# A change to a kernel

A Trainium2 kernel in raw Bass. Each change is traced through the code before it is run; then its result is given, and at the end why.

## The inputs

From the reference program:

~~~python
kernel_name = 'mk_xattn_ffn_d2_seqx_r4_1ad2f1'
~~~

The reference program's inputs, by name, type and shape:

~~~text
x: float32 [32, 256, 256]
ctx_768: float32 [32, 77, 192]
L0_xattn_Wq: float32 [256, 1024]
L0_xattn_Wk: float32 [192, 1024]
L0_xattn_Wv: float32 [192, 1024]
L0_xattn_Wo: float32 [1024, 256]
L0_xattn_bo: float32 [256]
L0_ffn_w_gate: int32 [768, 256]
L0_ffn_w_up: int32 [768, 256]
L0_ffn_w_down: int32 [256, 768]
L1_xattn_Wq: float32 [256, 1024]
L1_xattn_Wk: float32 [192, 1024]
L1_xattn_Wv: float32 [192, 1024]
L1_xattn_Wo: float32 [1024, 256]
L1_xattn_bo: float32 [256]
L1_ffn_rhs: float32 [256, 256]
~~~

## The kernel

This version passes the check below. Parts that the changes do not touch are left out, as marked.

~~~python
from contextlib import ExitStack
import numpy as np
import concourse.bass as bass
from concourse import mybir
ALU = mybir.AluOpType
ACT = mybir.ActivationFunctionType
F32 = mybir.dt.float32
F32R = mybir.dt.float32r
F16 = mybir.dt.float16
I32 = mybir.dt.int32
AX_X = mybir.AxisListType.X
P = 128
HEADS, DH = 16, 64
UNITS = 4
HPU = HEADS // UNITS
PPU = HPU // 2
EPS = 1e-5
INT8_MAX = 127.0
MAGIC = 1.5 * 2.0 ** 23
def xattn_ffn_kernel(nc, x, ctx, wq0, wk0, wv0, wo0, bo0, w_gate, w_up, w_down,
                     wq1, wk1, wv1, wo1, bo1, rhs, out):
    B, NQ, D = x.shape
    NK, DC = ctx.shape[1], ctx.shape[2]
    INNER = HEADS * DH
    HID = w_gate.shape[0]
    QT = NQ // P
    KT = D // P
    MT = INNER // P
    HC = HID // P
# ... lines 30 to 36 left out
    NB = 2 * B
    G_SCALE = 0.5 / INT8_MAX
    W_UP = 64.0
    Q_DOWN, O_DOWN = DH ** -0.5 / W_UP, 1.0 / W_UP
# ... lines 41 to 44 left out
    with stack:
        def sb(name, shape, dt, where=stack):
            return where.enter_context(nc.sbuf_tensor(name, shape, dt))
        def sem(name):
            return stack.enter_context(nc.semaphore(name))
# ... lines 50 to 60 left out
        bo_b = [sb(f"bo_b{l}", [P, D], F32) for l in range(2)]
# ... lines 62 to 67 left out
        x_in, xn = (x_pair[:, i, :].rearrange("p (t d) -> p t d", d=D) for i in range(2))
        st1 = sb("st1", [P, QT, 6], F32)
        mv1 = sb("mv1", [P, QT, 2], F32)
        ve1 = sb("ve1", [P, QT], F32)
        rs1 = sb("rs1", [P, QT], F32)
        psum = stack.enter_context(nc.psum_tensor("psum", [P, 8, 512], F32))
# ... lines 74 to 107 left out
        s_x = sem("s_x")
        s_st, s_mv, s_ve, s_rs, s_xn = (sem(f"s_{a}") for a in ("st", "mv", "ve", "rs", "xn"))
# ... lines 110 to 518 left out
        late_raw = sb("late_raw", [P, len(late_items), INNER], F32)
        x_res = sb("x_res", [P, QT, D], F32)
        xT_h = sb("xT_h", [P, KT, NQ], F16)
# ... lines 522 to 530 stand in the diff
        pr = sb("pr", [P, QT, HPU, NK], F32)
        p16 = [sb(f"p16_{i}", [P, QT, 2, HPU, P], F16) for i in range(2)]
        pT = [sb(f"pT_{i}", [P, 2 * HPU, NQ], F16) for i in range(2)]
        oT_h = sb("oT_h", [P, PPU, NQ], F16)
        oT_l = sb("oT_l", [P, PPU, NQ], F16)
        x1 = sb("x1", [P, QT, D], F32)
        st2 = sb("st2", [P, QT, 6], F32)
        mv2 = sb("mv2", [P, QT, 2], F32)
        rs2 = sb("rs2", [P, QT], F32)
        ve2 = sb("ve2", [P, QT], F32)
        x2 = sb("x2", [P, QT, D], F32)
# ... lines 542 to 546 left out
        hT_h = sb("hT_h", [P, HC, NQ], F16)
        hT_l = sb("hT_l", [P, HC, NQ], F16)
        am = sb("am", [P, QT], F32)
# ... lines 550 to 556 stand in the diff
        y = sb("y", [P, QT, D], F32)
# ... lines 558 to 564 stand in the diff
        s_vb = [sem(f"s_vb{g}") for g in range(2)]
        s_xr = sem("s_xr")
        s_y = sem("s_y")
        s_xt, s_xh, s_xl = sem("s_xt"), sem("s_xh"), sem("s_xl")
        s_q, s_qh, s_ql = sem("s_q"), sem("s_qh"), sem("s_ql")
        s_s, s_m = sem("s_s"), sem("s_m")
        s_e = sem("s_e")
        s_r, s_p = sem("s_r"), sem("s_p")
        s_ph, s_pl = sem("s_ph"), sem("s_pl")
        s_pgo = sem("s_pgo")
        s_pt = [sem(f"s_pt{i}") for i in range(2)]
        s_pv, s_oh, s_ol = sem("s_pv"), sem("s_oh"), sem("s_ol")
# ... lines 577 to 586 stand in the diff
        s_kz = sem("s_kz")
        x_src = [x.rearrange("b (t p) d -> b p t d", p=P), mid_d.rearrange("b (t p) d -> b p t d", p=P)]
        y_dst = [mid_d.rearrange("b (t p) d -> b p t d", p=P), out.rearrange("b (t p) d -> b p t d", p=P)]
        def as_f16(bank):
            return bank[:, 0, :].bitcast(F16).rearrange("p (k q) -> p k q", q=NQ)
        def batch_of(ap, b):
# ... lines 593 to 612 stand in the diff
                    if l2 == 0:
                        out.append(("down", 1))
# ... lines 615 to 624 stand in the diff
                return s_x2l, h
            if kind == "turned_q":
                return s_qe, h - 1 - B
            if kind == "gu":
                return s_hf, HC * (h - 1 if k == 0 else h - 2) + k + 1
# ... lines 630 to 661 stand in the diff
            @block.sync
            def _(sp):
                def load_keys(g, at, l):
                    for a in range(2):
                        sp.dma_start(kb[g][a * DH:(a + 1) * DH, :, :, a * NK:(a + 1) * NK].rearrange(
                            "p r m k -> p (r m) k"),
                            keys_d[l][a * DH:(a + 1) * DH, g, :, bass.ds(at, NK)]).then_inc(s_kb[g], 16)
                def load_values(g, at, l):
# ... lines 670 to 683 stand in the diff
                    return e if isinstance(e, int) else sp.snap(e)
                def load_late():
                    for k, item in enumerate(late_items):
                        d, src = late_raw[:, k, :], item[0]
                        if len(src.shape) == 3:
# ... lines 689 to 697 stand in the diff
                    if l0 is not None:
# ... lines 699 to 713 stand in the diff
                            load_keys(1, at_own, l0)
                            if l1 is not None:
                                sp.wait_ge(s_pv, n - 2)
                            load_values(0, at_own, l0)
                        if l0 is not None and u == 2:
                            if ln is not None:
                                sp.wait_ge(s_s, n + 2)
                                load_keys(0, at_next, ln)
# ... lines 722 to 730 stand in the diff
                            if l1 is not None:
                                sp.wait_ge(s_x1, h)
                            load_x(x_res[:, :, :], s_xr, b_own, l0)
                        if like == 0 and u == 3:
                            load_late()
                        if (u == 3 and l2 == 0) or (u == 2 and l2 == 1):
                            sp.wait_ge(*((s_yd, QT * (h - 1)) if l2 == 0 else (s_yq, h - 1 - B)))
# ... lines 738 to 741 left out
            def _(pe):
                def turn(dst, src):
                    for k in range(KT):
                        for t in range(QT):
                            last = pe.transpose(dst[:, k, t * P:(t + 1) * P], src[:, t, k * P:(k + 1) * P],
                                                (ident if src.dtype == F32 else ident16)[:, :])
                    return last
# ... lines 749 to 761 stand in the diff
                def queries(u, l, o):
                    for a in range(PPU):
                        w = slice((u * PPU + a) * P, (u * PPU + a + 1) * P)
                        terms = [(ww, xx, k) for k in range(KT) for ww, xx in
                                 ((wq_h[l], xT_h), (wq_h[l], xT_l), (wq_l[l], xT_h))]
                        for q, (ww, xx, k) in enumerate(terms):
                            last = pe.matmul(o[:, a, :], ww[:, k, w], xx[:, k, :], start=(q == 0),
                                             stop=(q == len(terms) - 1))
                    last.then_inc(s_q, 1)
# ... lines 771 to 795 left out
                def gate_up(c, o):
                    for a, w in ((0, wgT), (1, wuT)):
                        terms = [(k, xx) for k in range(KT) for xx in (x2T_h, x2T_l)]
                        for q, (k, xx) in enumerate(terms):
                            last = pe.matmul(o[:, a, :], w[:, k, c * P:(c + 1) * P], xx[:, k, :], start=(q == 0),
                                             stop=(q == len(terms) - 1))
                    last.then_inc(s_g, 1)
                def down(t, o):
                    terms = [(c, hh) for c in range(HC) for hh in (hT_h, hT_l)]
                    for q, (c, hh) in enumerate(terms):
                        last = pe.matmul(o[:, 0, :], hh[:, c, t * P:(t + 1) * P], wdT[:, c, :], start=(q == 0),
                                         stop=(q == len(terms) - 1))
                    last.then_inc(s_d, 1)
                def quantised(t, o):
                    for k in range(KT):
                        last = pe.matmul(o[:, 0, :], qiT[:, k, t * P:(t + 1) * P], rhs_q[:, k, :], start=(k == 0),
                                         stop=(k == KT - 1))
                    last.then_inc(s_a1, 1)
                pe.wait_ge(s_xn, QT)
# ... lines 815 to 826 stand in the diff
                    for u in range(UNITS):
                        two, three = (l0 if u >= d else l1 for d in (2, 3))
# ... lines 829 to 865 stand in the diff
                            pe.wait_ge(s_x2l, h)
                            gate_up(0, bank("gu", 0))
                bodies(pe, body)
            @block.scalar
            def _(act):
                def high(dst, src, scale=1.0):
# ... lines 872 to 880 stand in the diff
                    def tanh_gate(c, b):
                        act.wait_ge(s_g, HC * b + c + 1)
                        act.activation(th[:, c % 2, :], bank("gu", c)[:, 0, :], ACT.Tanh,
                                       scale=G_SCALE).then_inc(s_th, 1)
                    def high_hidden(c):
                        act.wait_ge(s_hf, HC * (h - 2) + c + 1)
                        high(hT_h[:, c, :], hf[:, c % 2, :]).then_inc(s_hh, 1)
# ... lines 888 to 894 stand in the diff
                        if l0 is not None:
                            if l1 is not None or u >= 2:
                                act.wait_ge(s_p, QT * (n + u - 1))
                            act.wait_ge(s_m, n + u + 1)
# ... lines 899 to 934 stand in the diff
                            act.activation(hi, late_raw[:, u, :], ACT.Copy, scale=scale).then_inc(s_lh, 1)
                bodies(act, body)
            @block.vector
# ... lines 938 to 962 stand in the diff
                    def hidden(c):
                        k = HC * (h - 2) + c
                        o = RG[gu0] if c == 0 else bank("gu", c)
                        dve.wait_ge(s_th, k + 1)
                        dve.scalar_tensor_tensor(out=sg[:, c % 2, :], in0=th[:, c % 2, :], scalar=1.0,
                                                 in1=o[:, 0, :], op0=ALU.add, op1=ALU.mult).then_inc(s_sg, 1)
                        dve.wait_ge(s_sg, k + 1)
                        if c >= 2:
                            dve.wait_ge(s_hl, k - 1)
                        dve.scalar_tensor_tensor(out=hf[:, c % 2, :], in0=o[:, 1, :], scalar=HID_SCALE,
                                                 in1=sg[:, c % 2, :], op0=ALU.mult, op1=ALU.mult).then_inc(s_hf, 1)
                    def out_rows(t):
                        dve.wait_ge(s_d, QT * (h - 2) + t + 1)
                        dve.wait_ge(s_yx, h - 1)
                        dve.scalar_tensor_tensor(out=y[:, t, :], in0=bank("down", t)[:, 0, :], scalar=FFN_SCALE,
                                                 in1=y[:, t, :], op0=ALU.mult, op1=ALU.add).then_inc(s_yd, 1)
                    def descale(t):
                        dve.wait_ge(s_a1, QT * (h - 2 - B) + t + 1)
# ... lines 981 to 1066 stand in the diff
                        if l1 == 0 and u == 3:
                            dve.wait_ge(s_x2h, h)
# ... lines 1069 to 1074 stand in the diff
                            dve.scalar_tensor_tensor(out=lo, in0=late_raw[:, u, :], scalar=scale,
                                                     in1=hi, op0=ALU.mult,
                                                     op1=ALU.subtract).then_inc(s_ll, 1)
                bodies(dve, body)
            @block.gpsimd
            def _(pool):
                for t in kb:
# ... lines 1082 to 1134 stand in the diff
        'L1_xattn_Wo', 'L1_xattn_bo', 'L1_ffn_rhs']
_OUTS = [((32, 256, 256), 'float32')]
def kernel(**inputs):
# ... lines 1138 to 1143 left out
    for name in _INS:
        a = _np.ascontiguousarray(inputs[name])
        arrays[f"in_{name}_dram"] = a
        args.append(nc.dram_tensor(f"in_{name}_dram", a.shape, _mybir.dt.from_np(a.dtype), kind="ExternalInput").ap())
    for i, (shape, dtype) in enumerate(_OUTS):
        dt = _mybir.dt.from_np(_np.dtype(dtype))
        args.append(nc.dram_tensor(f"out_{i}_dram", shape, dt, kind="ExternalOutput").ap())
# ... lines 1151 to 1153 left out
~~~

## The check

Each version is built for the chip and then run in the instruction-level simulator with its race detector on. The run must end, and the outputs must be finite and agree with the reference within bounds. A version can fail by a data race, a semaphore race, a deadlock, NaN or inf, wrong values, a read of memory that it has not written, or a refusal by the build. The simulator fills memory that was never written with NaN and refuses most reads of bytes that still belong to an earlier tile.

## Change 1, to the kernel above

~~~diff
--- before.py
+++ after.py
@@ -522,9 +522,9 @@
         xT_l = sb("xT_l", [P, KT, NQ], F16)
         kb = [sb(f"kb{g}", [P, 2, HALF, 2 * NK], F16) for g in range(2)]
         vb = [sb(f"vb{g}", [NK, 2, 2 * HPU * DH], F16) for g in range(2)]
-        qT_h = sb("qT_h", [P, PPU, NQ], F16)
-        qT_l = sb("qT_l", [P, PPU, NQ], F16)
-        nmax = sb("nmax", [P, QT, HPU], F32)
+        qT_h = [sb(f"qT_h{i}", [P, PPU, NQ], F16) for i in range(2)]
+        qT_l = [sb(f"qT_l{i}", [P, PPU, NQ], F16) for i in range(2)]
+        nmax = [sb(f"nmax{i}", [P, QT, HPU], F32) for i in range(2)]
         ex = [sb(f"ex{i}", [P, QT, HPU, NK], F32) for i in range(2)]
         den = [sb(f"den{i}", [P, QT, HPU], F32) for i in range(2)]
         rden = [sb(f"rden{i}", [P, QT, HPU], F32) for i in range(2)]
@@ -550,7 +550,6 @@
         lsc = sb("lsc", [P, QT], F32)
         linv = sb("linv", [P, QT], F32)
         q_a = sb("q_a", [P, QT, D], F32)
-        q_b = sb("q_b", [P, QT, D], F32)
         q_i = sb("q_i", [P, QT, D], F16)
         qiT = sb("qiT", [P, KT, NQ], F16)
         ya = sb("ya", [P, QT, D], F32)
@@ -558,7 +557,7 @@
         SC = psum[:, 0:2, 0:HPU * NK]
         OV = psum[:, 4, :].rearrange("p (a q) -> p a q", q=NQ)
         OA = psum[:, 5, :].rearrange("p (t d) -> p t d", d=D)
-        RG = [psum[:, 6 + i, :].rearrange("p (a q) -> p a q", q=NQ) for i in range(2)]
+        RG = [psum[:, i, :].rearrange("p (a q) -> p a q", q=NQ) for i in (6, 7, 2, 3)]
         s_late = sem("s_late")
         s_lh, s_ll = sem("s_lh"), sem("s_ll")
         s_kb = [sem(f"s_kb{g}") for g in range(2)]
@@ -577,10 +576,12 @@
         s_oa = sem("s_oa")
         s_xb, s_x1 = sem("s_xb"), sem("s_x1")
         s_st2, s_mv2, s_ve2, s_rs2, s_x2 = (sem(f"s_{a}") for a in ("st2", "mv2", "ve2", "rs2", "x2"))
+        s_xgo, s_x2go = sem("s_xgo"), sem("s_x2go")
+        s_stgo, s_st2go = sem("s_stgo"), sem("s_st2go")
         s_xt2, s_x2h, s_x2l = sem("s_xt2"), sem("s_x2h"), sem("s_x2l")
         s_g, s_th, s_sg, s_hf, s_hh, s_hl = (sem(f"s_{a}") for a in ("g", "th", "sg", "hf", "hh", "hl"))
         s_d, s_yd = sem("s_d"), sem("s_yd")
-        s_am, s_ls, s_li, s_qa, s_qb, s_qi = (sem(f"s_{a}") for a in ("am", "ls", "li", "qa", "qb", "qi"))
+        s_am, s_ls, s_li, s_qa, s_qi = (sem(f"s_{a}") for a in ("am", "ls", "li", "qa", "qi"))
         s_yx, s_yq = sem("s_yx"), sem("s_yq")
         s_qt, s_qe = sem("s_qt"), sem("s_qe")
         s_a1, s_ya = sem("s_a1"), sem("s_ya")
@@ -593,20 +594,22 @@
             return ap[bass.ds(b, 1)].rearrange("o p t d -> (o p) t d")
         def layer_of(g):
             return None if g < 0 or g >= NB else g // B
-        def uses(l2, l1, l0, ln):
+        def uses(l2, l1, l0, ln, lnn):
             out = []
             for u in range(UNITS):
-                if l0 is not None and (u < UNITS - 1 or ln is not None):
+                if l0 is not None and (u < 2 or ln is not None):
                     out.append(("q", u))
                 if l2 == 0:
-                    out += [[("gu", 1), ("gu", 2)], [("gu", 3), ("gu", 4)], [], [("down", 0)]][u]
-                if l2 == 1:
-                    out += [[], [("turned_q", 0), ("down", 0), ("down", 1)], [], []][u]
-                if u == 2:
+                    out += [[("gu", 1), ("gu", 2)], [("gu", 3)], [("gu", 5)], [("down", 0)]][u]
+                if l2 == 1 and u == 0:
+                    out.append(("turned_q", 0))
+                if u == 1:
                     if l0 is not None and ln is not None:
                         out.append(("turned_x", 0))
                     if l2 == 0:
-                        out.append(("gu", 5))
+                        out.append(("gu", 4))
+                    if l2 == 1:
+                        out += [("down", 0), ("down", 1)]
                 if u == 3:
                     if l1 == 0:
                         out.append(("turned_x2", 0))
@@ -615,10 +618,10 @@
                     if l1 == 0:
                         out.append(("gu", 0))
             return out
-        def released(use, h, l2, l1):
+        def released(use, h, l2):
             kind, k = use
             if kind == "q":
-                return s_ql, UNITS * h + k + 2
+                return s_ql, UNITS * h + k + 3
             if kind == "turned_x":
                 return s_xl, h + 2
             if kind == "turned_x2":
@@ -630,32 +633,36 @@
             if l2 == 0:
                 return s_yd, QT * (h - 2) + k + 1
             return s_ya, QT * (h - 2 - B) + k + 1
-        kinds, gu0 = {}, None
-        ring = [(("turned_x", 0), -1), (("q", UNITS - 1), -1)]
-        place = 0
+        kinds, gu0, place = {}, None, 1
+        last_use = [(("q", 2), -1), (("q", 3), -1), (("turned_x", 0), -1), None]
         for h in range(NB + 2):
-            ls = tuple(layer_of(h + d) for d in (-2, -1, 0, 1))
-            plan, here = {}, []
-            for q, use in enumerate(uses(*ls)):
-                before = (ring + here)[-2]
-                plan[use] = ((place + q) % 2, before)
-                here.append((use, 0))
-            place += len(here)
-            ring = [(use, d - 1) for use, d in (ring + here)[-2:]]
+            ls = tuple(layer_of(h + d) for d in (-2, -1, 0, 1, 2))
+            plan = {}
+            for use in uses(*ls):
+                if use[0] == "q":
+                    where = use[1] % 2
+                else:
+                    where = 2 + place % 2
+                    place += 1
+                before = last_use[where]
+                plan[use] = (where, before and (before[0], before[1] - h))
+                last_use[where] = (use, h)
             kinds[h] = (ls, plan, gu0)
             gu0 = plan[("gu", 0)][0] if ("gu", 0) in plan else None
-        for loop in (range(3, B - 1), range(B + 3, NB - 1)):
-            assert all(kinds[h] == kinds[loop[0]] for h in loop)
+        LOOPS = ((3, B - 2), (B + 3, NB - 2))
+        for first, last in LOOPS:
+            assert all(kinds[h] == kinds[first] for h in range(first, last))
         def bodies(eng, body):
             def one(h, like):
                 ls, plan, gu0 = kinds[like]
                 body(h, plan, like, gu0, *ls)
-            for first, last in ((3, B - 1), (B + 3, NB - 1)):
+            for first, last in LOOPS:
                 for h in range(first - 3, first):
                     one(h, h)
                 with eng.Fori(first, last) as h:
                     one(h, first)
                 one(last, last)
+                one(last + 1, last + 1)
             one(NB, NB)
             one(NB + 1, NB + 1)
         with nc.Block() as block:
@@ -670,14 +677,13 @@
                     src = vals_d[l].rearrange("r k c -> k r c")[bass.ds(at, NK), :,
                                                                g * 2 * HPU * DH:(g + 1) * 2 * HPU * DH]
                     sp.dma_start(vb[g][:, :, :], src).then_inc(s_vb[g], 16)
-                def turn_probabilities(n, i, p_free):
-                    for t in range(QT):
-                        if t == 0 and p_free is not None:
-                            sp.wait_ge(s_pv, p_free)
-                        sp.wait_ge(s_pl, QT * n + t + 1)
-                        sp.sem_inc(s_pgo, 1)
-                        sp.dma_start_transpose(pT[i][:, :, t * P:(t + 1) * P],
-                                               p16[i][:, t, :, :, :].rearrange("p r h k -> p (r h k)")).then_inc(s_pt[i], 16)
+                def turn_probabilities(n, i, t, p_free):
+                    if p_free is not None:
+                        sp.wait_ge(s_pv, p_free)
+                    sp.wait_ge(s_pl, QT * n + t + 1)
+                    sp.sem_inc(s_pgo, 1)
+                    sp.dma_start_transpose(pT[i][:, :, t * P:(t + 1) * P],
+                                           p16[i][:, t, :, :, :].rearrange("p r h k -> p (r h k)")).then_inc(s_pt[i], 16)
                 def load_x(dst, s, b, l):
                     sp.dma_start(dst, batch_of(x_src[l], b)).then_inc(s, 16)
                 def ready(e):
@@ -689,9 +695,11 @@
                             d = d.rearrange("p (t d) -> p t d", d=D)
                         sp.dma_start(d, src).then_inc(s_late, 16)
                 sp.sem_inc(s_y, 16)
+                sp.wait_ge(s_xn, QT)
+                load_x(x_in[:, :, :], s_x, 1, 0)
                 sp.wait_ge(s_kz, 4)
                 load_keys(0, 0, 0)
-                def body(h, plan, like, gu0, l2, l1, l0, ln):
+                def body(h, plan, like, gu0, l2, l1, l0, ln, lnn):
                     n = UNITS * h
                     if l2 is not None:
                         b_out = ready(h - 2 - l2 * B)
@@ -699,15 +707,14 @@
                         b_own = ready(h - l0 * B)
                         at_own = ready((h - l0 * B) * NK)
                     if ln is not None:
-                        b_next = ready(h + 1 - ln * B)
                         at_next = ready((h + 1 - ln * B) * NK)
+                    if lnn is not None:
+                        b_far = ready(h + 2 - lnn * B)
                     for u in range(UNITS):
-                        if l0 is not None and ln is not None:
-                            if u == 0:
-                                if ln == 1:
-                                    sp.wait_ge(s_y, 16 * (h + 3 - B))
-                                sp.wait_ge(s_xn, QT * (h + 1))
-                                load_x(x_in[:, :, :], s_x, b_next, ln)
+                        one = l0 if u >= 1 else l1
+                        p_free = n + u - 2 if l1 is not None or u == UNITS - 1 else None
+                        if one is not None:
+                            turn_probabilities(n + u - 1, (u - 1) % 2, 0, p_free)
                         if l0 is not None and u == 0:
                             if l1 is not None:
                                 sp.wait_ge(s_s, n)
@@ -722,9 +729,13 @@
                             if l1 is not None:
                                 sp.wait_ge(s_pv, n)
                             load_values(1, at_own, l0)
-                        if (l0 if u >= 1 else l1) is not None:
-                            turn_probabilities(n + u - 1, (u - 1) % 2,
-                                               n + u - 2 if l1 is not None or u == UNITS - 1 else None)
+                        if one is not None:
+                            turn_probabilities(n + u - 1, (u - 1) % 2, 1, None)
+                        if lnn is not None and u == 1:
+                            if lnn == 1:
+                                sp.wait_ge(s_y, 16 * (h + 4 - B))
+                            sp.wait_ge(s_xn, QT * (h + 2))
+                            load_x(x_in[:, :, :], s_x, b_far, lnn)
                         if u == 3 and l0 is not None:
                             if l0 == 1:
                                 sp.wait_ge(s_y, 16 * (h + 2 - B))
@@ -749,13 +760,14 @@
                 def scores(n, u, k_need):
                     pe.wait_ge(s_ql, n + 1)
                     pe.wait_ge(s_kb[u // 2], k_need)
+                    i = u % 2
                     for t in range(QT):
                         if not (isinstance(n, int) and n == 0):
                             pe.wait_ge(s_e, QT * (n - 1) + t + 1)
                         for a in range(PPU):
                             o = SC[:, t, a * 2 * NK:(a + 1) * 2 * NK]
                             ts = slice(t * P, (t + 1) * P)
-                            for q, (w, part) in enumerate(((qT_h, 0), (qT_h, 1), (qT_l, 0))):
+                            for q, (w, part) in enumerate(((qT_h[i], 0), (qT_h[i], 1), (qT_l[i], 0))):
                                 last = pe.matmul(o, w[:, a, ts], kb[u // 2][:, part, u % 2 * PPU + a, :], start=(q == 0),
                                                  stop=(q == 2))
                     last.then_inc(s_s, 1)
@@ -812,15 +824,18 @@
                                          stop=(k == KT - 1))
                     last.then_inc(s_a1, 1)
                 pe.wait_ge(s_xn, QT)
-                turn(RG[0], xn).then_inc(s_xt, 1)
+                turn(RG[2], xn).then_inc(s_xt, 1)
                 pe.wait_ge(s_xl, 1)
-                queries(0, 0, RG[1])
-                def body(h, plan, like, gu0, l2, l1, l0, ln):
+                queries(0, 0, RG[0])
+                queries(1, 0, RG[1])
+                def body(h, plan, like, gu0, l2, l1, l0, ln, lnn):
                     n = UNITS * h
                     def bank(*use):
-                        where, (before, d) = plan[use]
-                        ls = kinds[like + d][0] if like + d >= 0 else (None, None, None, 0)
-                        pe.wait_ge(*released(before, h + d, ls[0], ls[1]))
+                        where, before = plan[use]
+                        if before is not None:
+                            d = before[1]
+                            l2_then = kinds[like + d][0][0] if like + d >= 0 else None
+                            pe.wait_ge(*released(before[0], h + d, l2_then))
                         return RG[where]
                     if like == B - 1:
                         pe.wait_ge(s_ll, len(late_items))
@@ -829,37 +844,38 @@
                         if l0 is not None:
                             scores(n + u, u, 32 * (h + 1))
                         if ("q", u) in plan:
-                            if u == UNITS - 1:
+                            if u == 2:
                                 pe.wait_ge(s_xl, h + 2)
-                            queries((u + 1) % UNITS, l0 if u < UNITS - 1 else ln, bank("q", u))
+                            queries((u + 2) % UNITS, l0 if u < 2 else ln, bank("q", u))
+                        if l2 == 0 and u == 2:
+                            gate_up(5, bank("gu", 5))
                         if three is not None:
                             if u == 3 and l1 is not None:
                                 pe.wait_ge(s_x1, h)
                             project(n + u - 3, (u - 3) % UNITS, three)
                         if l2 == 0 and u < 2:
-                            gate_up(2 * u + 1, bank("gu", 2 * u + 1))
-                        if ("turned_x", 0) in plan and u == 2:
+                            gate_up((1, 3)[u], bank("gu", (1, 3)[u]))
+                        if ("turned_x", 0) in plan and u == 1:
                             pe.wait_ge(s_xn, QT * (h + 2))
                             turn(bank("turned_x", 0), xn).then_inc(s_xt, 1)
                         if two is not None:
                             weigh_values(n + u - 2, (u - 2) % UNITS, 16 * (h if u < 2 else h + 1),
                                          32 * (2 * h + (u - 2) // 2 + 1))
-                        if l2 == 0 and u == 3:
-                            pe.wait_ge(s_hl, HC * (h - 1))
-                            down(0, bank("down", 0))
-                        if l2 == 1 and u == 1:
+                        if l2 == 0 and u < 2:
+                            gate_up((2, 4)[u], bank("gu", (2, 4)[u]))
+                        if l2 == 1 and u == 0:
                             pe.wait_ge(s_qi, h - 1 - B)
                             turn(as_f16(bank("turned_q", 0)), q_i).then_inc(s_qt, 1)
-                        if l1 == 0 and u == 3:
-                            pe.wait_ge(s_x2, QT * h)
-                            turn(bank("turned_x2", 0), x2).then_inc(s_xt2, 1)
-                        if l2 == 0 and u < 3:
-                            c = (2, 4, 5)[u]
-                            gate_up(c, bank("gu", c))
                         if l2 == 1 and u == 1:
                             pe.wait_ge(s_qe, h - 1 - B)
                             for t in range(QT):
                                 quantised(t, bank("down", t))
+                        if l2 == 0 and u == 3:
+                            pe.wait_ge(s_hl, HC * (h - 1))
+                            down(0, bank("down", 0))
+                        if l1 == 0 and u == 3:
+                            pe.wait_ge(s_x2, QT * h)
+                            turn(bank("turned_x2", 0), x2).then_inc(s_xt2, 1)
                         if l2 == 0 and u == 3:
                             down(1, bank("down", 1))
                         if l1 == 0 and u == 3:
@@ -871,10 +887,11 @@
                 def high(dst, src, scale=1.0):
                     return act.activation(dst, src, ACT.Copy, scale=scale)
                 act.wait_ge(s_xt, 1)
-                high(xT_h[:, :, :], RG[0]).then_inc(s_xh, 1)
-                act.wait_ge(s_q, 1)
-                high(qT_h[:, :, :], RG[1], Q_DOWN).then_inc(s_qh, 1)
-                def body(h, plan, like, gu0, l2, l1, l0, ln):
+                high(xT_h[:, :, :], RG[2]).then_inc(s_xh, 1)
+                for i in range(2):
+                    act.wait_ge(s_q, i + 1)
+                    high(qT_h[i][:, :, :], RG[i], Q_DOWN).then_inc(s_qh, 1)
+                def body(h, plan, like, gu0, l2, l1, l0, ln, lnn):
                     n = UNITS * h
                     def bank(*use):
                         return RG[plan[use][0]]
@@ -888,7 +905,7 @@
                     def exponentials(i, t):
                         for b in range(HPU):
                             last = act.activation(ex[i][:, t, b, :], SC[:, t, b * NK:(b + 1) * NK], ACT.Exp,
-                                                  bias=nmax[:, t, b:b + 1], accum_out=den[i][:, t, b:b + 1])
+                                                  bias=nmax[i][:, t, b:b + 1], accum_out=den[i][:, t, b:b + 1])
                         last.then_inc(s_e, 1)
                     for u in range(UNITS):
                         two = l0 if u >= 2 else l1
@@ -899,36 +916,34 @@
                             exponentials(u % 2, 0)
                         if l2 == 0:
                             high_hidden((0, 2, 4, 5)[u])
-                        if l2 == 1 and u == 1:
-                            act.wait_ge(s_qb, h - 1 - B)
-                            act.activation(q_i[:, :, :], q_b[:, :, :], ACT.Copy, bias=-MAGIC).then_inc(s_qi, 1)
-                        if ("q", u) in plan:
-                            act.wait_ge(s_q, n + u + 2)
-                            high(qT_h[:, :, :], bank("q", u), Q_DOWN).then_inc(s_qh, 1)
+                        if l2 == 0 and u == 2:
+                            tanh_gate(5, h - 2)
+                        if ("turned_x", 0) in plan and u == 1:
+                            act.wait_ge(s_xt, h + 2)
+                            high(xT_h[:, :, :], bank("turned_x", 0)).then_inc(s_xh, 1)
                         if l0 is not None:
                             exponentials(u % 2, 1)
                         if l2 == 0 and u < 2:
-                            tanh_gate(2 * u + 1, h - 2)
-                        if ("turned_x", 0) in plan and u == 2:
-                            act.wait_ge(s_xt, h + 2)
-                            high(xT_h[:, :, :], bank("turned_x", 0)).then_inc(s_xh, 1)
+                            tanh_gate((1, 3)[u], h - 2)
+                        if ("q", u) in plan:
+                            act.wait_ge(s_q, n + u + 3)
+                            high(qT_h[u % 2][:, :, :], bank("q", u), Q_DOWN).then_inc(s_qh, 1)
                         if two is not None:
                             act.wait_ge(s_pv, n + u - 1)
                             high(oT_h[:, :, :], OV).then_inc(s_oh, 1)
+                        if l2 == 0 and u < 2:
+                            high_hidden((1, 3)[u])
+                            tanh_gate((2, 4)[u], h - 2)
                         if l1 == 0 and u == 3:
                             act.wait_ge(s_xt2, h)
                             high(x2T_h[:, :, :], bank("turned_x2", 0)).then_inc(s_x2h, 1)
-                        if l2 == 0 and u < 2:
-                            high_hidden(2 * u + 1)
-                        if l2 == 1 and u == 0:
-                            act.wait_ge(s_li, h - 1 - B)
+                        if l1 == 0 and u == 3:
+                            tanh_gate(0, h - 1)
+                        if l1 == 1 and u == 3:
+                            act.wait_ge(s_li, h - B)
                             for t in range(QT):
                                 act.activation(q_a[:, t, :], x2[:, t, :], ACT.Copy, scale=linv[:, t:t + 1],
                                                bias=MAGIC).then_inc(s_qa, 1)
-                        if l2 == 0 and u < 3:
-                            tanh_gate((2, 4, 5)[u], h - 2)
-                        if l1 == 0 and u == 3:
-                            tanh_gate(0, h - 1)
                         if like == 1:
                             _, hi, lo, scale = late_items[u]
                             act.wait_ge(s_late, 16 * len(late_items))
@@ -938,25 +953,23 @@
             def _(dve):
                 def low(dst, src, hi):
                     return dve.tensor_tensor(dst, src, hi, ALU.subtract)
-                def low_q(src):
-                    return dve.scalar_tensor_tensor(out=qT_l[:, :, :], in0=src, scalar=Q_DOWN, in1=qT_h[:, :, :],
+                def low_q(i, src):
+                    return dve.scalar_tensor_tensor(out=qT_l[i][:, :, :], in0=src, scalar=Q_DOWN, in1=qT_h[i][:, :, :],
                                                     op0=ALU.mult, op1=ALU.subtract)
-                def stats(src, st, s_done):
+                def statistics(src, st, mv, s_st_, s_go, s_mv_, g):
                     for t in range(QT):
-                        dve.bn_stats(st[:, t, :], src[:, t, :]).then_inc(s_done, 1)
-                def aggregate(st, mv, s_done):
+                        dve.bn_stats(st[:, t, :], src[:, t, :]).then_inc(s_st_, 1)
+                    dve.wait_ge(s_st_, QT * (g + 1))
+                    dve.sem_inc(s_go, 1)
                     for t in range(QT):
-                        dve.bn_aggr(mv[:, t, :], st[:, t, :]).then_inc(s_done, 1)
-                def normalise(dst, src, mv, rs, s_rs_, s_done, g):
-                    dve.wait_ge(s_rs_, g + 1)
-                    for t in range(QT):
-                        dve.tensor_scalar(dst[:, t, :], src[:, t, :], mv[:, t, 0:1], rs[:, t:t + 1],
-                                          ALU.subtract, ALU.mult).then_inc(s_done, 1)
+                        dve.bn_aggr(mv[:, t, :], st[:, t, :]).then_inc(s_mv_, 1)
                 dve.wait_ge(s_xh, 1)
-                low(xT_l[:, :, :], RG[0], xT_h[:, :, :]).then_inc(s_xl, 1)
+                low(xT_l[:, :, :], RG[2], xT_h[:, :, :]).then_inc(s_xl, 1)
                 dve.wait_ge(s_qh, 1)
-                low_q(RG[1]).then_inc(s_ql, 1)
-                def body(h, plan, like, gu0, l2, l1, l0, ln):
+                low_q(0, RG[0]).then_inc(s_ql, 1)
+                dve.wait_ge(s_x, 32)
+                statistics(x_in, st1, mv1, s_st, s_stgo, s_mv, 1)
+                def body(h, plan, like, gu0, l2, l1, l0, ln, lnn):
                     n = UNITS * h
                     def bank(*use):
                         return RG[plan[use][0]]
@@ -981,86 +994,73 @@
                         dve.scalar_tensor_tensor(out=ya[:, t, :], in0=bank("down", t)[:, 0, :],
                                                  scalar=lsc[:, t:t + 1], in1=rhs_sb[:, :], op0=ALU.mult,
                                                  op1=ALU.mult).then_inc(s_ya, 1)
+                    def high_probabilities(u, t):
+                        i = u % 2
+                        dve.wait_ge(s_e, QT * (n + u) + t + 1)
+                        dve.reciprocal(rden[i][:, t, :], den[i][:, t, :]).then_inc(s_r, 1)
+                        if l1 is not None or u >= 2:
+                            dve.wait_ge(s_pt[i], 32 * (2 * h + (u - 2) // 2 + 1))
+                        dve.wait_ge(s_r, QT * (n + u) + t + 1)
+                        r = rden[i][:, t, :].unsqueeze(2).to_broadcast([P, HPU, NK])
+                        dve.tensor_tensor(p16[i][:, t, 0, :, 0:NK], ex[i][:, t, :, :], r, ALU.mult).then_inc(s_ph, 1)
                     for u in range(UNITS):
-                        one, two = (l0 if u >= d else l1 for d in (1, 2))
+                        three = l0 if u >= 3 else l1
                         if l0 is not None:
                             dve.wait_ge(s_s, n + u + 1)
-                            dve.tensor_reduce(nmax[:, :, :], SC.rearrange("p t (h k) -> p t h k", k=NK), AX_X,
+                            dve.tensor_reduce(nmax[u % 2][:, :, :], SC.rearrange("p t (h k) -> p t h k", k=NK), AX_X,
                                               ALU.max, negate=True).then_inc(s_m, 1)
-                        if one is not None:
-                            if l1 is not None or u == UNITS - 1:
-                                dve.wait_ge(s_pt[(u - 1) % 2], 32 * (2 * h + (u - 3) // 2 + 1))
-                            for t in range(QT):
-                                dve.wait_ge(s_p, QT * (n + u - 1) + t + 1)
-                                dve.tensor_copy(p16[(u - 1) % 2][:, t, 0, :, 0:NK], pr[:, t, :, :]).then_inc(s_ph, 1)
+                        if three is not None:
+                            dve.wait_ge(s_oh, n + u - 2)
+                            low(oT_l[:, :, :], OV, oT_h[:, :, :]).then_inc(s_ol, 1)
                         if l2 == 0:
                             hidden((0, 2, 4, 5)[u])
-                        if l0 is not None and ln is not None and u == 2:
-                            normalise(xn, x_in, mv1, rs1, s_rs, s_xn, h + 1)
-                        if l2 == 1 and u == 1:
-                            dve.wait_ge(s_qa, QT * (h - 1 - B))
-                            dve.tensor_scalar(q_b[:, :, :], q_a[:, :, :], MAGIC - INT8_MAX, MAGIC + INT8_MAX,
-                                              ALU.max, ALU.min).then_inc(s_qb, 1)
-                        if l0 is not None and ln is not None and u == 1:
-                            dve.wait_ge(s_x, 16 * (h + 2))
-                            stats(x_in, st1, s_st)
-                            dve.wait_ge(s_st, QT * (h + 2))
-                        if l2 == 1 and u == 0:
-                            normalise(x2, x1, mv2, rs2, s_rs2, s_x2, h - 2)
-                        if l1 == 1 and u == 3:
-                            dve.wait_ge(s_x1, h)
-                            stats(x1, st2, s_st2)
-                            dve.wait_ge(s_st2, QT * h)
-                        if l1 == 0 and u == 3:
-                            normalise(x2, x1, mv2, rs2, s_rs2, s_x2, h - 1)
+                        if l0 is not None and (u < 3 or ln is not None):
+                            dve.wait_ge(s_qh, n + u + 2)
+                            low_q((u + 1) % 2, RG[(u + 1) % 2]).then_inc(s_ql, 1)
                         if l2 == 1 and u == 1:
                             dve.wait_ge(s_qt, h - 1 - B)
-                            dve.tensor_copy(qiT[:, :, :], as_f16(bank("turned_q", 0))).then_inc(s_qe, 1)
-                        if ("q", u) in plan:
-                            dve.wait_ge(s_qh, n + u + 2)
-                            low_q(bank("q", u)).then_inc(s_ql, 1)
-                        if l1 == 1 and u == 3:
-                            aggregate(st2, mv2, s_mv2)
-                        if l0 is not None and ln is not None and u == 1:
-                            aggregate(st1, mv1, s_mv)
+                            dve.tensor_scalar(qiT[:, :, :], as_f16(bank("turned_q", 0)), -INT8_MAX, None,
+                                              ALU.max).then_inc(s_qe, 1)
+                        if l0 is not None:
+                            high_probabilities(u, 0)
+                        if ("turned_x", 0) in plan and u == 1:
+                            dve.wait_ge(s_xh, h + 2)
+                            low(xT_l[:, :, :], bank("turned_x", 0), xT_h[:, :, :]).then_inc(s_xl, 1)
+                        if l2 == 0 and u < 2:
+                            hidden((1, 3)[u])
                         if l2 == 1 and u == 0:
-                            g = h - 2 - B
-                            dve.wait_ge(s_x2, QT * (h - 1))
-                            dve.tensor_reduce(am[:, :], x2[:, :, :], AX_X, ALU.max,
-                                              apply_absolute_value=True).then_inc(s_am, 1)
-                            dve.wait_ge(s_am, g + 1)
-                            dve.tensor_scalar(lsc[:, :], am[:, :], 1e-12, 1.0 / INT8_MAX, ALU.max,
-                                              ALU.mult).then_inc(s_ls, 1)
-                            dve.wait_ge(s_ls, g + 1)
-                            dve.reciprocal(linv[:, :], lsc[:, :]).then_inc(s_li, 1)
-                        if l0 is not None:
-                            dve.wait_ge(s_e, QT * (n + u + 1))
-                            dve.reciprocal(rden[u % 2][:, :, :], den[u % 2][:, :, :]).then_inc(s_r, 1)
-                        if l2 == 0 and u < 2:
-                            hidden(2 * u + 1)
+                            dve.wait_ge(s_qa, QT * (h - 1 - B))
+                            dve.tensor_scalar(q_i[:, :, :], q_a[:, :, :], MAGIC + INT8_MAX, MAGIC,
+                                              ALU.min, ALU.subtract).then_inc(s_qi, 1)
                         if l1 is not None and u == 2:
                             dve.wait_ge(s_oa, h)
                             dve.wait_ge(s_xb, h)
+                            if like != 1:
+                                dve.wait_ge(s_x2, QT * (h - 1))
                             if l2 == 0:
                                 dve.wait_ge(s_yx, h - 1)
                             elif l2 == 1:
                                 dve.wait_ge(s_yq, h - 1 - B)
                             dve.scalar_tensor_tensor(out=x1[:, :, :], in0=OA, scalar=O_DOWN, in1=x_res[:, :, :],
                                                      op0=ALU.mult, op1=ALU.add).then_inc(s_x1, 1)
+                        if l1 == 1 and u == 3:
+                            g = h - 1 - B
+                            dve.wait_ge(s_x2, QT * h)
+                            dve.tensor_reduce(am[:, :], x2[:, :, :], AX_X, ALU.max,
+                                              apply_absolute_value=True).then_inc(s_am, 1)
                         if l2 == 0 and u == 3:
                             out_rows(0)
-                        if ("turned_x", 0) in plan and u == 2:
-                            dve.wait_ge(s_xh, h + 2)
-                            low(xT_l[:, :, :], bank("turned_x", 0), xT_h[:, :, :]).then_inc(s_xl, 1)
-                        if l1 == 0 and u == 2:
+                        if l0 is not None:
+                            high_probabilities(u, 1)
+                        if l1 == 1 and u == 3:
+                            dve.wait_ge(s_am, g + 1)
+                            dve.tensor_scalar(lsc[:, :], am[:, :], 1e-12, 1.0 / INT8_MAX, ALU.max,
+                                              ALU.mult).then_inc(s_ls, 1)
+                            dve.wait_ge(s_ls, g + 1)
+                            dve.reciprocal(linv[:, :], lsc[:, :]).then_inc(s_li, 1)
+                        if l1 is not None and u == 2:
                             dve.wait_ge(s_x1, h)
-                            stats(x1, st2, s_st2)
-                            dve.wait_ge(s_st2, QT * h)
-                        if two is not None:
-                            dve.wait_ge(s_oh, n + u - 1)
-                            low(oT_l[:, :, :], OV, oT_h[:, :, :]).then_inc(s_ol, 1)
-                        if l1 == 0 and u == 2:
-                            aggregate(st2, mv2, s_mv2)
+                            statistics(x1, st2, mv2, s_st2, s_st2go, s_mv2, h - 1)
                         if l2 == 1 and u == 1:
                             for t in range(QT):
                                 descale(t)
@@ -1069,6 +1069,9 @@
                             low(x2T_l[:, :, :], bank("turned_x2", 0), x2T_h[:, :, :]).then_inc(s_x2l, 1)
                         if l2 == 0 and u == 3:
                             out_rows(1)
+                        if lnn is not None and u == 3:
+                            dve.wait_ge(s_x, 16 * (h + 3))
+                            statistics(x_in, st1, mv1, s_st, s_stgo, s_mv, h + 2)
                         if like == 2:
                             _, hi, lo, scale = late_items[u]
                             dve.wait_ge(s_lh, u + 1)
@@ -1082,53 +1085,62 @@
                     pool.memset(t[:, :, :, :], 0.0).then_inc(s_kz, 1)
                 for t in p16:
                     pool.memset(t[:, :, :, :, :], 0.0).then_inc(s_kz, 1)
-                def inverse_deviation(mv, ve, rs, s_mv_, s_ve_, s_rs_, g):
+                def normalise(dst, src, mv, ve, rs, s_mv_, s_ve_, s_rs_, s_done, s_go, g):
                     pool.wait_ge(s_mv_, QT * (g + 1))
                     pool.tensor_tensor(ve[:, :], mv[:, :, 1], eps[:, :], ALU.add).then_inc(s_ve_, 1)
                     pool.wait_ge(s_ve_, g + 1)
                     pool.tensor_tensor(rs[:, :], ve[:, :], half_neg[:, :], ALU.pow).then_inc(s_rs_, 1)
-                def body(h, plan, like, gu0, l2, l1, l0, ln):
+                    pool.wait_ge(s_rs_, g + 1)
+                    pool.sem_inc(s_go, 1)
+                    for t in range(QT):
+                        pool.tensor_scalar(dst[:, t, :], src[:, t, :], mv[:, t, 0:1], rs[:, t:t + 1],
+                                           ALU.subtract, ALU.mult).then_inc(s_done, 1)
+                def body(h, plan, like, gu0, l2, l1, l0, ln, lnn):
                     n = UNITS * h
                     def low_hidden(c):
                         pool.wait_ge(s_hh, HC * (h - 2) + c + 1)
                         pool.tensor_tensor(hT_l[:, c, :], hf[:, c % 2, :], hT_h[:, c, :],
                                            ALU.subtract).then_inc(s_hl, 1)
+                    def low_probabilities(u, t):
+                        i = u % 2
+                        pool.wait_ge(s_r, QT * (n + u) + t + 1)
+                        r = rden[i][:, t, :].unsqueeze(2).to_broadcast([P, HPU, NK])
+                        pool.tensor_tensor(pr[:, t, :, :], ex[i][:, t, :, :], r, ALU.mult).then_inc(s_p, 1)
+                        pool.wait_ge(s_p, QT * (n + u) + t + 1)
+                        pool.wait_ge(s_ph, QT * (n + u) + t + 1)
+                        pool.tensor_tensor(p16[i][:, t, 1, :, 0:NK], pr[:, t, :, :], p16[i][:, t, 0, :, 0:NK],
+                                           ALU.subtract).then_inc(s_pl, 1)
                     for u in range(UNITS):
-                        if (l0 if u >= 1 else l1) is not None:
-                            for t in range(QT):
-                                pool.wait_ge(s_ph, QT * (n + u - 1) + t + 1)
-                                d = p16[(u - 1) % 2]
-                                pool.tensor_tensor(d[:, t, 1, :, 0:NK], pr[:, t, :, :], d[:, t, 0, :, 0:NK],
-                                                   ALU.subtract).then_inc(s_pl, 1)
-                        if l1 == 0 and u == 3:
-                            inverse_deviation(mv2, ve2, rs2, s_mv2, s_ve2, s_rs2, h - 1)
-                        if l2 == 0:
-                            low_hidden((0, 2, 4, 5)[u])
+                        if u == 0 and l0 is not None and ln is not None:
+                            pool.wait_ge(s_xt, h + 1)
+                            normalise(xn, x_in, mv1, ve1, rs1, s_mv, s_ve, s_rs, s_xn, s_xgo, h + 1)
+                        if u == 0 and l1 is not None:
+                            pool.wait_ge(s_xr, 16 * h)
+                            bias = bo_b[l1][:, :].unsqueeze(1).to_broadcast([P, QT, D])
+                            pool.tensor_tensor(x_res[:, :, :], x_res[:, :, :], bias, ALU.add).then_inc(s_xb, 1)
+                        if l1 is not None and u == 3:
+                            if l1 == 0 or like == B + 1:
+                                if like != 1:
+                                    pool.wait_ge(s_xt2, h - 1)
+                            else:
+                                pool.wait_ge(s_qa, QT * (h - 1 - B))
+                            normalise(x2, x1, mv2, ve2, rs2, s_mv2, s_ve2, s_rs2, s_x2, s_x2go, h - 1)
                         if l2 == 1 and u == 2:
                             pool.wait_ge(s_y, 16 * (h - 1))
                             pool.wait_ge(s_ya, QT * (h - 1 - B))
                             pool.tensor_tensor(y[:, :, :], ya[:, :, :], x1[:, :, :], ALU.add).then_inc(s_yq, 1)
-                        if l1 == 1 and u == 3:
-                            inverse_deviation(mv2, ve2, rs2, s_mv2, s_ve2, s_rs2, h - 1)
+                        if l2 == 0:
+                            low_hidden((0, 2, 4, 5)[u])
                         if l0 is not None:
-                            pool.wait_ge(s_r, n + u + 1)
-                            if not (isinstance(n, int) and n + u == 0):
-                                pool.wait_ge(s_pl, QT * (n + u))
-                            for t in range(QT):
-                                r = rden[u % 2][:, t, :].unsqueeze(2).to_broadcast([P, HPU, NK])
-                                pool.tensor_tensor(pr[:, t, :, :], ex[u % 2][:, t, :, :], r, ALU.mult).then_inc(s_p, 1)
-                        if u == 1 and l0 is not None and ln is not None:
-                            inverse_deviation(mv1, ve1, rs1, s_mv, s_ve, s_rs, h + 1)
-                        if u == 0 and l1 is not None:
-                            pool.wait_ge(s_xr, 16 * h)
-                            bias = bo_b[l1][:, :].unsqueeze(1).to_broadcast([P, QT, D])
-                            pool.tensor_tensor(x_res[:, :, :], x_res[:, :, :], bias, ALU.add).then_inc(s_xb, 1)
+                            low_probabilities(u, 0)
                         if l2 == 0 and u == 1:
                             pool.wait_ge(s_y, 16 * (h - 1))
                         if l2 == 0 and u < 2:
-                            low_hidden(2 * u + 1)
+                            low_hidden((1, 3)[u])
                         if l2 == 0 and u == 1:
                             pool.tensor_copy(y[:, :, :], x1[:, :, :]).then_inc(s_yx, 1)
+                        if l0 is not None:
+                            low_probabilities(u, 1)
                 bodies(pool, body)
 _INS = ['x', 'ctx_768', 'L0_xattn_Wq', 'L0_xattn_Wk', 'L0_xattn_Wv', 'L0_xattn_Wo', 'L0_xattn_bo',
         'L0_ffn_w_gate', 'L0_ffn_w_up', 'L0_ffn_w_down', 'L1_xattn_Wq', 'L1_xattn_Wk', 'L1_xattn_Wv',
~~~

### Trace

1. The diff, hunk by hunk.
- Buffers: `qT_h`, `qT_l` and `nmax` become pairs. `q_b` goes.
- `RG` becomes banks (6, 7, 2, 3).
- New semaphores are `s_xgo, s_x2go, s_stgo, s_st2go`. `s_qb` goes.
- Plan: `uses`, `released` and the ring builder change. Queries sit in RG[u%2], other uses alternate RG[2], RG[3]. Loops become (3, B-2) and (B+3, NB-2).
- SP: the transposes are split around the loads, and x is loaded two steps ahead.
- PE: queries run two units ahead, and gate_up, turn and down are reordered.
- ACT: indexed q and nmax, reordered gates, and q_a moved to u==3 with l1==1.
- DVE: `statistics`, `high_probabilities`, and a min/subtract writing q_i.
- Pool: takes normalise, and keeps the low probabilities.

2. PSUM banks. SC is banks 0 and 1, OV is 4, OA is 5, RG is 6, 7, 2, 3. Are 2 and 3 used elsewhere? The printed views name only 0:2, 4, 5 and 6+. Setup code in lines 110 to 518 is left out, and its use of `psum` is not shown. Lines 771 to 795 (weigh_values, project) are hidden, but they write OV and OA by name. No clash is printed.

3. Query ring. Prologue: queries(0) into RG[0], queries(1) into RG[1], so s_q=2. Body h=0, u=0: ("q",0) has where 0, before (("q",2),-1). `released` gives UNITS*(-1)+2+3=1, so s_ql>=1. DVE's prologue low_q(0, RG[0]) makes that 1. u=1: before ("q",3),-1 gives 2. Who makes s_ql 2? DVE at u=0: wait s_qh n+u+2=2, then low_q(1, RG[1]), s_ql=2. u=2: before ("q",0), 0 gives 3, made by DVE at u=1. PE at u=0 needs scores with s_ql>=1. Consistent.

4. Overwriting qT_h. ACT at unit u waits s_q>=n+u+3 and writes qT_h[u%2]. The reader was scores(n+u) with qT_h[u%2]. PE issues scores(n+u) before queries for n+u+2, and matmuls complete in order, so s_q n+u+3 implies the scores have read. DVE low_q at unit u writes qT_l[(u+1)%2], value n+u+1, after s_qh n+u+2, which ACT gave after s_q n+u+2, which follows scores(n+u-1), the last reader. Closed by `act.wait_ge(s_q, n + u + 3)`.

5. nmax[u%2] is written by DVE after s_s n+u+1. The previous reader is ACT exponentials of n+u-2. PE's scores n+u wait s_e QT*(n+u-1)+t+1, which follows those exponentials in ACT order. Closed. Does DVE's reduce of SC read both tiles before PE rewrites? PE waits s_e, and ACT waited s_m. Closed.

6. Is ex[i]/den[i] free when ACT writes unit n+u? ACT waits `s_p >= QT*(n+u-1)`. Pool reads ex for n+u-2 and counts s_p to QT*(n+u-1). DVE also reads ex into p16 high and counts s_ph. Pool's low_probabilities waits s_r, multiplies and increments s_p, and only afterwards waits s_ph. So the last s_p of n+u-2, t=1, proves Pool's read and DVE's reciprocal, but DVE's `p16 ... ex` at t=1 counts s_ph and need not be finished then. Does another wait close it? ACT waits `s_m >= n+u+1`. DVE issues that reduce after unit n+u-2's high_probabilities on its queue, but issue order is not completion. Between them lies unit n+u-1's whole DVE stretch, including `dve.wait_ge(s_r, ...)` on its own later reciprocals. The Vector engine is strict FIFO; reads of the earlier op precede a later op's completed increment. So s_m after several later DVE ops covers the read.

7. rden[i][:, t]: DVE rewrites it in unit n+u, and Pool's reader is n+u-2. DVE waits s_e QT*(n+u)+t+1, from ACT, which waited s_p QT*(n+u-1). For h=0, u<2 there is no wait and no earlier use. Closed by the s_p wait.

8. p16[i] high: DVE waits s_pt[i]>=32*(2h+(u-2)//2+1). At h=1, u=0: 32*(2-1+1)=64. Two tiles of n=0 give 32 and n=2 gives 64. Unit 4 follows n=2: right. At h=0, u=2: 32*1. Right. Pool's low write follows s_ph. First use: high writes by DVE after memset? Pool's memsets carry s_kz, and SP waits s_kz>=4. DVE's write of p16 at unit 0 has what wait? s_r is its own; s_e comes from ACT after scores, which need s_kb[0], loaded by SP after s_kz 4. So it is ordered. In the old text the s_p wait gave the order; now the key load gives it.

9. pr: Pool writes pr[:, t] for n+u after its own subtract read of n+u-1. The old code waited `s_pl >= QT*(n+u)`; that wait is gone. Is the order kept? The subtract for (n+u-1, t) precedes by several Pool ops. For t=0, in between stands unit n+u-1's low_probabilities(.,1), with `pool.wait_ge(s_p, ...)`. pr[:, t] is partition-aligned, the same core reading then writing; each Q7 core runs its share in order. A wait on s_p of a later Pool op also proves earlier ones in FIFO. For t=1, the following op is (n+u+1, 0) with its s_p wait, then the t=1 write. That closes it too.

10. x_in chain. SP prologue waits s_xn QT, and loads batch 1: s_x 32. DVE statistics g=1 waits s_x 32, then s_st 2*2=4, so the seeded first statistics must have counted 2; that setup is not shown. Pool at h=0 waits s_xt 1, normalises with s_mv 4, g=1, s_xn=4. SP at h=0, u=1 waits s_xn 4 and loads batch 2, s_x 48. DVE u=3 waits 16*3=48, statistics g=2. mv1 rewritten there: is Pool's read done? s_x 48 follows s_xn 4. Closed. st1 rewritten after bn_aggr read: far earlier on DVE, and s_mv reached Pool. xn overwritten: Pool waited s_xt h+1. In the turn, PE waits s_xn QT*(h+2) = 4 at h=0. Good.

11. s_xgo, s_stgo and the like are incremented by sem_inc and no printed wait uses them. The old `s_pgo` had the same form: a sem_inc between a wait and the consumer. A semaphore incremented only by sem_inc, with no wait on it, is no hazard.

12. RG[2], RG[3] ring. place starts 1, last_use[2] = ("turned_x",0),-1, giving s_xl h+2 = 1 when h=-1. At h=0, uses: turned_x goes to where 3, before None. At h=1 (l1=0): turned_x at u=1 to RG[2], before ("turned_x",-1): ("turned_x",0) at prologue, s_xl >= 1. Then turned_x2 to 3, before turned_x at h=0, s_xl 2. Then gu 0 to 2, before turned_x of h=1, s_xl 3. The listing order must match PE order. With l2=0: uses lists gu1, gu2 at u=0; gu3, turned_x, gu4 at u=1; gu5; down0, turned_x2, down1, gu0. PE: gate_up 1, gate_up 2; gate_up 3, turn, gate_up 4; gate_up 5; down0, turned_x2, down1, gu0. It matches. Ten uses per step, even, so the place repeats with period.

13. Loop uniformity. Steady step has 10 (plus q) uses, place parity constant. At l2==1: turned_q, turned_x, down0, down1: 4 uses. The asserts cover h in [3,B-2). At h=B-2, lnn = layer_of(B) = 1, so it differs and is peeled; h=B-1 is the second peel. For loop `like`=3: `if like != 1` and `like == B + 1` are constants; h=B+1 is peeled in range(B, B+3). Good. At NB-2, lnn is None: peeled, and NB-1 too.

14. l2==0 with the hidden reads: DVE `hidden(0)` at u=0 uses RG[gu0]; release of gu, k=0 is HC*(h-1)+1 with h the use's step, hf count at step h+1: HC*(h+1-2)+1. Right. ACT tanh order 0 (prior), 1, 2, 3, 4, 5: at u=0 tanh 1 and 2; u=1 tanh 3 and 4; u=2 tanh 5. th[:, c%2] is rewritten by tanh(c) after hidden(c-2)'s sg read: tanh_gate(2) follows high_hidden(0) and (1), each waiting s_hf. tanh 1 follows high_hidden(0); tanh 3 follows high_hidden(2), (1); tanh 4 follows high_hidden(3); tanh 5 follows high_hidden(4). tanh 0 of the next step follows high_hidden(5). Closed by those s_hf waits.

15. Does that ring deadlock? PE gate_up(2) at u=0 needs the bank of gu 0, s_hf from hidden(0), DVE u=0. gate_up(3) needs hidden(1), late in DVE u=0, before which DVE waits s_e t=0 and s_qh n+2. s_qh n+2 comes from ACT in the previous unit. The PE at u=0 does weigh_values(n-2), needing s_pt and s_ol. At u=1, PE's scores need s_e both tiles of unit 0 and s_ql n+2, all without PE. ACT u=1 turned_x sits between exponentials, waits s_xt h+2; PE's turn at u=1 follows scores, queries, project(n-2), gate_up(3). project waits s_ol for n-2. DVE's low(oT_l) for n-2 at u=1 stands after the reduce, needing s_oh n-1, given by ACT u=0 after s_pv n-1. Fine. gate_up(4) needs s_xl? Its bank's predecessor by alternation is gu3, whose hidden is DVE u=1 after turned_x; the PE work that this needs, gate_up(3) and the turn, stands before gate_up(4) in PE's order. Turned_x's predecessor is gu2, hidden(2) early in u=1: fine.

16. Is weigh_values(n-2) at u=0 able to get its s_pt? SP turns probabilities n-1 at u=0, and n-2 at the previous u=3. SP order at u=0: turn(n-1, t=0) waits s_pv n-2 and s_pl of n-1, then waits s_s n, then s_pv n-2. All earlier. At u=2: turn(n+1, t0) waits s_pv n, which PE gives at u=1 (weigh n-1). Load waits s_s n+2, given at PE u=1. Fine. SP u=1 x load waits s_xn QT*(h+2), Pool u=0, which needs s_mv QT*(h+2) from the previous u=3. Fine. `s_y` 16*(h+4-B) at h=B-2 is 32: seed 16 plus one store of batch 0; the wait at h gives batch h+2-B stored. Batch 0 is written at step 2, long before. At h=NB-3 batch B-1 of layer 0 is stored at step B+1. Fine.

17. Pool u=3 normalise of x2 waits s_mv2 from DVE u=2's end, and s_xt2 h-1 (PE's last turn of x2). DVE at u=3 l1==1 waits s_x2 before high_probabilities(3,1). Pool's normalise precedes its own u=3 low probabilities. DVE statistics at u=2 is after high_probabilities(2,1) and does not need Pool u=3. Pool u=2 with l2==1: y = ya + x1, waits s_ya, from DVE u=1's descale. Pool u=2's y comes before low_probabilities(2,.); PE quantised at u=1 precedes. DVE at u=2 x1 write waits s_yq: Pool, fine.

18. x2 overwrites for l1==1. Pool waits s_qa QT*(h-1-B): at h=B+2 this is 2, made by ACT at h=B+1, u=3. At h=B+1, s_xt2 h-1=B: batch B-1 turned at h=B, u=3, count B. DVE's am reduction read of the old x2 precedes s_li, which ACT awaited before s_qa. Closed. linv: ACT reads at step h; DVE rewrites next step, after q_a was awaited at u=0 `s_qa`. lsc: descale at h, u=1 reads and counts s_ya, which Pool awaited before its s_yq; DVE waits that s_yq at u=2, before the rewrite at u=3. q_a rewritten at u=3: DVE q_i read occurred at u=0, and ACT's s_li wait follows it on DVE. q_i rewrite at u=0: PE's turn read of the previous, s_qt awaited at DVE u=1. All closed.

19. Quantise arithmetic. q_a = x*linv + MAGIC, fp32 rounded. q_i = min(q_a, MAGIC+127) - MAGIC in F16, then max with -127 at the qiT copy, F16 from PSUM. Integers are small, exact. A PE transpose of f16 gives F16 PSUM, read by DVE: legal. `tensor_scalar` with None second scalar and one op fits.

20. Pool `tensor_scalar` with pointer scalars mv and rs, SBUF only: legal. Cross-core reads: each stays in its partitions, with s_rs waits. Broadcast input r on Pool and DVE is SBUF. x1 reuse: DVE u=2 waits s_x2 QT*(h-1), so Pool read x1 first; `like != 1` skips it at h=1, where it would be 0.

21. x_res add on Pool at u=0 waits s_xr 16*h, loaded by SP at u=3 of step h-1 after s_x1 h-1. Closed. y at l2==0, u=1: `tensor_copy(y, x1)` then out_rows waits s_yx. x1 rewrite waits s_yx. Closed.

22. Weighing. The riskiest new accesses are the DVE read of ex without its own semaphore to ACT (step 6), closed by `act.wait_ge(s_m, n + u + 1)`, and the Pool rewrite of pr (step 9), closed by the intervening `pool.wait_ge(s_p, ...)`. Banks 2 and 3 hang on unseen setup. No fault stands; the forecast is a pass.

Verdict before the run: it passes the check (chance of passing: 77 in 100).

### Result

The version passed the check. It also gave the right result on a Trainium2 chip.

## Why change 1 passed

A near version deadlocked:

~~~text
DeadlockException: Deadlock detected!
simulate(): machine quiescent with 24 timeline(s) still parked — deadlock:
  core 0 I-3401: parked on SemWait { wait: SyncWait { sync_type: semaphore, id: 155, ant_name: Some("s_ql"), wait_mode: sem_ge_imm, wait_value: Some(14), wait_reg: None }, receive_overhead_ns: 29 }
  core 0 I-6469: parked on SemWait { wait: SyncWait { sync_type: semaphore, id: 182, ant_name: Some("s_g"), wait_mode: sem_ge_imm, wait_value: Some(7), wait_reg: None }, receive_overhead_ns: 8 }
[cut]
~~~

From that version to this one (the hunks that bear on the fault; 12 others are left out):

~~~diff
--- before.py
+++ after.py
@@ -631,19 +634,20 @@
                 return s_yd, QT * (h - 2) + k + 1
             return s_ya, QT * (h - 2 - B) + k + 1
-        NR = len(RG)
-        kinds, gu0, q3 = {}, None, 2
-        last_use = [(("turned_x", 0), -1), (("q", 2), -1), (("q", 3), -1), None]
+        kinds, gu0, place = {}, None, 1
+        last_use = [(("q", 2), -1), (("q", 3), -1), (("turned_x", 0), -1), None]
         for h in range(NB + 2):
-            place = 3
             ls = tuple(layer_of(h + d) for d in (-2, -1, 0, 1, 2))
             plan = {}
             for use in uses(*ls):
-                before = last_use[place % NR]
-                plan[use] = (place % NR, before and (before[0], before[1] - h))
-                last_use[place % NR] = (use, h)
-                place += 1
-            kinds[h] = (ls, plan, gu0, q3)
+                if use[0] == "q":
+                    where = use[1] % 2
+                else:
+                    where = 2 + place % 2
+                    place += 1
+                before = last_use[where]
+                plan[use] = (where, before and (before[0], before[1] - h))
+                last_use[where] = (use, h)
+            kinds[h] = (ls, plan, gu0)
             gu0 = plan[("gu", 0)][0] if ("gu", 0) in plan else None
-            q3 = plan[("q", 3)][0] if ("q", 3) in plan else None
         LOOPS = ((3, B - 2), (B + 3, NB - 2))
         for first, last in LOOPS:
@@ -1012,5 +1017,5 @@
                         if l0 is not None and (u < 3 or ln is not None):
                             dve.wait_ge(s_qh, n + u + 2)
-                            low_q((u + 1) % 2, RG[q3] if u == 0 else bank("q", u - 1)).then_inc(s_ql, 1)
+                            low_q((u + 1) % 2, RG[(u + 1) % 2]).then_inc(s_ql, 1)
                         if l2 == 1 and u == 1:
                             dve.wait_ge(s_qt, h - 1 - B)
~~~

The easiest break was a deadlock through the shared query and gate banks. The near version dealt every use into one ring, `place % NR`, restarting at `place = 3` each step. Recounted with the `uses` of the version that passed (no printed hunk changes it) for `h` = 2, where all of `l2`, `l1`, `l0` are layer 0, `uses` lists 14 entries. `("gu", 0)` is last, and four places earlier stands `("q", 3)` of the same step. Its release is `s_ql` >= 4*2+3+3 = 14, the value printed for I-3401 (likely PE).

That count comes from `low_q` at `u` = 0 of `h` = 3, after DVE's `dve.wait_ge(s_s, n + u + 1)`, that is 13. PE issues those scores only after `gate_up(0, ...)`. The cycle is PE and DVE; I-6469 (likely ACT, `tanh_gate(0, h - 1)`) waits for that gate, `s_g` 7 with six gates per step.

This version sets `where = use[1] % 2` for queries and `where = 2 + place % 2` for the rest. The predecessor of `("gu", 0)` here is `("turned_x2", 0)`, released by `s_x2l`, which PE awaits there anyway. A query's predecessor needs `s_ql` n+u+1, the count that `scores` of that unit already awaited. The rule comes from the code; the message confirms it.

The trace in hindsight. Forecast right. Step 15 decided the deadlock question, but tested only units 0 and 1: it checked `gate_up(2)`, `gate_up(3)`, `gate_up(4)` and `turned_x`, not the unit-3 use `("gu", 0)`, where the near version stops. Step 3's query counts are right, without noting that they equal the wait in `scores`. Step 22 ranked `ex` and `pr` as riskiest and passed over the ring.

Two false figures. Step 4: "value n+u+1"; `low_q` at unit u brings `s_ql` to n+u+2 (2 at n = 0, u = 0). Step 9: for t=1 "the following op is (n+u+1, 0)"; after the subtract of (n+u-1, 1) Pool runs `low_probabilities` for (n+u, 0), whose `s_p` wait precedes the t=1 write of n+u, so the order it claims still holds.

Step 2 (banks 2 and 3 in setup) and step 10 (first statistics count) rested on left-out lines; the pass settles both for the simulator and the chip run showed the right result. The races weighed in steps 6 and 9 raised no detector report.

To carry over. When uses are dealt to rotating PSUM banks, find each use's predecessor in that bank at the first full step, especially for the last use of a step, and check that its release does not need work that the waiting engine issues later.
